# Router logits computed expert-major in PSUM bank 7, copied to SBUF and transposed back, with new semaphores between the tensor and scalar engines

A Trainium2 kernel in raw Bass, reviewed for correctness before it was run.

## The reference

~~~python
import numpy as np
import jax
import jax.numpy as jnp
def _softmax(x, axis=-1):
    return jax.nn.softmax(x, axis=axis)
def _gelu(x):
    return jax.nn.gelu(x, approximate=True)
def _silu(x):
    return jax.nn.silu(x)
def _sigmoid(x):
    return jax.nn.sigmoid(x)
def _layernorm(x, axis=-1, eps=1e-05):
    m = jnp.mean(x, axis=axis, keepdims=True)
    v = jnp.var(x, axis=axis, keepdims=True)
    return (x - m) / jnp.sqrt(v + eps)
def _scatter_add(tgt, idx, src, axis=0):
    return tgt.at[idx].add(src)
def _segment_sum(src, seg, n):
    return jax.ops.segment_sum(src, seg, n)
kernel_name = 'mk_seq_preln_d1_jaxref_r4_a699bd'
def setup_inputs(seed: int=0):
    np.random.seed(seed)
    _w = jnp.asarray
    def _L0_attn_setup():
        import jax, jax.numpy as jnp
        import numpy as np
        from jax import lax
        DIM = 256
        B, N = (4, 1024)
        def _rmsnorm(x, gamma):
            scale = jnp.asarray(x.shape[-1], x.dtype) ** 0.5
            norm = jnp.sqrt(jnp.sum(x * x, axis=-1, keepdims=True))
            return x / jnp.maximum(norm, 1e-12) * scale * gamma
        key = jax.random.key(seed)
        k1, k2 = jax.random.split(key)
        x = jax.random.normal(k1, (B, N, DIM), dtype=jnp.float32)
        w_qkva = jax.random.normal(k2, (3 * DIM, DIM), dtype=jnp.float32) * DIM ** (-0.5)
        gamma = jnp.ones((DIM,), dtype=jnp.float32)
        return {'x': x, 'w_qkva': w_qkva, 'gamma': gamma}
    _L0_attn_in = _L0_attn_setup()
    def _L0_ffn_setup():
        import jax, jax.numpy as jnp
        import numpy as np
        B, L, M = (4, 512, 256)
        G, E = (8, 8)
        CAP_FACTOR = 2.0
        def _ffn_size(m, widening=8.0):
            f = int(widening * m) * 2 // 3
            return f + (8 - f) % 8
        H = _ffn_size(M)
        def _gating_top2(logits, C):
            Gd, Sd, Ed = logits.shape
            raw = jax.nn.softmax(logits, axis=-1)
            idx1 = jnp.argmax(raw, axis=-1)
            m1 = jax.nn.one_hot(idx1, Ed, dtype=logits.dtype)
            gate1 = jnp.sum(raw * m1, axis=-1)
            rest = raw * (1.0 - m1)
            idx2 = jnp.argmax(rest, axis=-1)
            m2 = jax.nn.one_hot(idx2, Ed, dtype=logits.dtype)
            gate2 = jnp.sum(rest * m2, axis=-1)
            p1 = jnp.cumsum(m1, axis=-2) - m1
            m1 = m1 * (p1 < C).astype(m1.dtype)
            p1 = jnp.sum(p1 * m1, axis=-1)
            m1_flat = jnp.sum(m1, axis=-1)
            m1_count = jnp.sum(m1, axis=-2)
            p2 = jnp.cumsum(m2, axis=-2) - m2 + m1_count[:, None, :]
            m2 = m2 * (p2 < C).astype(m2.dtype)
            p2 = jnp.sum(p2 * m2, axis=-1)
            m2_flat = jnp.sum(m2, axis=-1)
            gate1 = gate1 * m1_flat
            gate2 = gate2 * m2_flat
            c1 = (gate1[..., None] * jax.nn.one_hot(idx1, Ed, dtype=jnp.float32))[..., None] * jax.nn.one_hot(p1.astype(jnp.int32), C, dtype=jnp.float32)[:, :, None, :]
            c2 = (gate2[..., None] * jax.nn.one_hot(idx2, Ed, dtype=jnp.float32))[..., None] * jax.nn.one_hot(p2.astype(jnp.int32), C, dtype=jnp.float32)[:, :, None, :]
            combine = (c1 + c2).astype(logits.dtype)
            dispatch = (combine != 0).astype(logits.dtype)
            return (dispatch, combine)
        key = jax.random.key(seed)
        k0, k1, k2, k3, k4 = jax.random.split(key, 5)
        return {'inputs': jax.random.normal(k0, (B, L, M), jnp.float32), 'router_w': jax.random.normal(k1, (M, E), jnp.float32) * 0.02, 'w0_kernel': jax.random.normal(k2, (E, M, H), jnp.float32) * 0.02, 'w1_kernel': jax.random.normal(k3, (E, M, H), jnp.float32) * 0.02, 'wo_kernel': jax.random.normal(k4, (E, H, M), jnp.float32) * 0.02}
    _L0_ffn_in = _L0_ffn_setup()
    _d = {'L0_attn_x': _L0_attn_in['x'], 'L0_attn_w_qkva': _L0_attn_in['w_qkva'], 'L0_attn_gamma': _L0_attn_in['gamma'], 'L0_ffn_router_w': _L0_ffn_in['router_w'], 'L0_ffn_w0_kernel': _L0_ffn_in['w0_kernel'], 'L0_ffn_w1_kernel': _L0_ffn_in['w1_kernel'], 'L0_ffn_wo_kernel': _L0_ffn_in['wo_kernel']}
    _x0 = _d['L0_attn_x']
    _d['L0_attn_x'] = jax.random.normal(jax.random.fold_in(jax.random.key(seed), 1), (8, 1024, 256), dtype=_x0.dtype)
    del _x0
    return _d
def reference(L0_attn_x, L0_attn_w_qkva, L0_attn_gamma, L0_ffn_router_w, L0_ffn_w0_kernel, L0_ffn_w1_kernel, L0_ffn_wo_kernel):
    def _L0_attn_ref(x, w_qkva, gamma):
        import jax, jax.numpy as jnp
        import numpy as np
        from jax import lax
        DIM = 256
        B, N = (4, 1024)
        def _rmsnorm(x, gamma):
            scale = jnp.asarray(x.shape[-1], x.dtype) ** 0.5
            norm = jnp.sqrt(jnp.sum(x * x, axis=-1, keepdims=True))
            return x / jnp.maximum(norm, 1e-12) * scale * gamma
        h = _rmsnorm(x, gamma)
        qkva = jnp.einsum('bnd,ed->bne', h, w_qkva)
        q, kv, a = jnp.split(qkva, 3, axis=-1)
        a = jax.nn.sigmoid(a)
        def binary_operator(e_i, e_j):
            a_i, kv_i = e_i
            a_j, kv_j = e_j
            return (a_j * a_i, a_j * kv_i + kv_j)
        _, y = lax.associative_scan(binary_operator, (a, kv), axis=1)
        return q * y
    def _L0_ffn_ref(inputs, router_w, w0_kernel, w1_kernel, wo_kernel):
        import jax, jax.numpy as jnp
        import numpy as np
        B, L, M = (4, 512, 256)
        G, E = (8, 8)
        CAP_FACTOR = 2.0
        def _ffn_size(m, widening=8.0):
            f = int(widening * m) * 2 // 3
            return f + (8 - f) % 8
        H = _ffn_size(M)
        def _gating_top2(logits, C):
            Gd, Sd, Ed = logits.shape
            raw = jax.nn.softmax(logits, axis=-1)
            idx1 = jnp.argmax(raw, axis=-1)
            m1 = jax.nn.one_hot(idx1, Ed, dtype=logits.dtype)
            gate1 = jnp.sum(raw * m1, axis=-1)
            rest = raw * (1.0 - m1)
            idx2 = jnp.argmax(rest, axis=-1)
            m2 = jax.nn.one_hot(idx2, Ed, dtype=logits.dtype)
            gate2 = jnp.sum(rest * m2, axis=-1)
            p1 = jnp.cumsum(m1, axis=-2) - m1
            m1 = m1 * (p1 < C).astype(m1.dtype)
            p1 = jnp.sum(p1 * m1, axis=-1)
            m1_flat = jnp.sum(m1, axis=-1)
            m1_count = jnp.sum(m1, axis=-2)
            p2 = jnp.cumsum(m2, axis=-2) - m2 + m1_count[:, None, :]
            m2 = m2 * (p2 < C).astype(m2.dtype)
            p2 = jnp.sum(p2 * m2, axis=-1)
            m2_flat = jnp.sum(m2, axis=-1)
            gate1 = gate1 * m1_flat
            gate2 = gate2 * m2_flat
            c1 = (gate1[..., None] * jax.nn.one_hot(idx1, Ed, dtype=jnp.float32))[..., None] * jax.nn.one_hot(p1.astype(jnp.int32), C, dtype=jnp.float32)[:, :, None, :]
            c2 = (gate2[..., None] * jax.nn.one_hot(idx2, Ed, dtype=jnp.float32))[..., None] * jax.nn.one_hot(p2.astype(jnp.int32), C, dtype=jnp.float32)[:, :, None, :]
            combine = (c1 + c2).astype(logits.dtype)
            dispatch = (combine != 0).astype(logits.dtype)
            return (dispatch, combine)
        Bb, Ll, Mm = inputs.shape
        S = Bb * Ll // G
        x = inputs.reshape(G, S, Mm)
        logits = jnp.einsum('GSM,ME->GSE', x, router_w)
        cap = int(CAP_FACTOR * S / E)
        C = (cap + 3) // 4 * 4
        dispatch, combine = _gating_top2(logits, C)
        expert_inputs = jnp.einsum('GSEC,GSM->EGCM', dispatch, x)
        layer_w0 = jnp.einsum('EGCM,EMH->EGCH', expert_inputs, w0_kernel)
        layer_w1 = jnp.einsum('EGCM,EMH->EGCH', expert_inputs, w1_kernel)
        hidden = jax.nn.gelu(layer_w0, approximate=True) * layer_w1
        expert_outputs = jnp.einsum('EGCH,EHM->EGCM', hidden, wo_kernel)
        out = jnp.einsum('EGCM,GSEC->GSM', expert_outputs, combine)
        return out.reshape(Bb, Ll, Mm)
    x = L0_attn_x
    x = x + _L0_attn_ref(_layernorm(x, axis=-1), L0_attn_w_qkva, L0_attn_gamma)
    x = x + _L0_ffn_ref(_layernorm(x, axis=-1), L0_ffn_router_w, L0_ffn_w0_kernel, L0_ffn_w1_kernel, L0_ffn_wo_kernel)
    return x
_drawn_inputs = setup_inputs
def setup_inputs(seed=0):
    import zlib
    import numpy as np
    out = dict(_drawn_inputs(seed))
    spreads = {'L0_attn_gamma': (1.0, 0.2)}
    factors = {'L0_ffn_router_w': 8.0,
     'L0_ffn_w0_kernel': 8.0,
     'L0_ffn_w1_kernel': 8.0,
     'L0_ffn_wo_kernel': 8.0}
    for name, (base, spread) in spreads.items():
        noise = np.random.default_rng([zlib.crc32(name.encode()), seed]).standard_normal(out[name].shape)
        drawn = base * np.exp(spread * noise) if base else spread * noise
        out[name] = jnp.asarray(drawn.astype(out[name].dtype))
    for name, factor in factors.items():
        out[name] = (out[name] * factor).astype(out[name].dtype)
    return out
~~~

## The kernel before

This version passed the check below.

Parts that the change does not touch are left out, as marked.

~~~python
from contextlib import ExitStack
import numpy as np
import concourse.bass as bass
from concourse import mybir
F32 = mybir.dt.float32
F32R = mybir.dt.float32r
BF16 = mybir.dt.bfloat16
I32 = mybir.dt.int32
ALU = mybir.AluOpType
ACT = mybir.ActivationFunctionType
AXX = mybir.AxisListType.X
P = 128
PREPARE = (5, 7)
LN_EPS = 1e-5
NORM_MIN = 1e-12
FREE_MUL = 2
FREE_DOWN = 3
FREE_ROWS = 2
class Turn:
    def __init__(self, value):
        self.value = value
    def plus(self, n):
# ... lines 23 to 31 left out
class Chain:
# ... lines 33 to 40 left out
    def end(self):
        assert self.n == self.per, (self.n, self.per)
def lines(ap):
    return ap.rearrange("p (i q c) -> p q i c", q=4, c=4)
def build(nc, x_in, w_qkva, gamma_in, router_in, w0_in, w1_in, wo_in, out):
    G, S, D = x_in.shape
    E, _, H = w0_in.shape
    CAP = (2 * S // E + 3) // 4 * 4
    KD = D // P
    TILES = S // P
    HT = TILES // 2
    T = HT * P
    NCH = 3 * D // P
    HC = -(-H // P)
    HLAST = H - (HC - 1) * P
    REC = 8
    RING = 4
    GT1, GT2, EX1, TOK, SRC = range(5)
    ESLOTS = G * CAP
    NSLOT = E * ESLOTS
    FT = ESLOTS // T
    FJ = T // P
    NTOK = G * S
    UCOL = 2 * KD * P
    WCOL = UCOL + D
    STAGES = 4
    XSLOTS = 3
    XG = TILES * D
    LEAD = 96
    AHEAD = 12
    assert (G, KD, TILES, FT, T, FJ) == (8, 2, 8, 4, 512, 4) and E * 16 <= P
    slots = nc.dram_tensor("slots", [NSLOT + 4 * S, REC], F32, kind="Internal").ap()
    x2_rows = [nc.dram_tensor(f"x2_rows{t}", [2 * S + 1, D], F32, kind="Internal").ap() for t in range(FT)]
    out_rows = out.rearrange("g s c -> (g s) c")
    with ExitStack() as ctx:
        def sb(name, shape, dt=F32):
            return ctx.enter_context(nc.sbuf_tensor(name, shape, dt))
        def sem(name):
            return ctx.enter_context(nc.semaphore(name))
        xring = sb("xring", [P, XSLOTS * XG])
# ... lines 81 to 95 left out
        z = sb("z", [P, 2, KD, T])
        x2nT = sb("x2nT", [P, KD, T])
        whi = sb("whi", [P, HC, UCOL], F32R)
        wlo = sb("wlo", [P, HC, UCOL], F32R)
        wo = sb("wo", [P, HC, 2, D], F32R)
        stage = sb("stage", [P, STAGES, WCOL])
        hhi = sb("hhi", [P, 3, T], F32R)
        hlo = sb("hlo", [P, 3, T], F32R)
        ident = sb("ident", [P, P])
        before = sb("before", [P, P], BF16)
        ones = sb("ones", [P, P], BF16)
        router = sb("router", [P, KD, E])
        gamma = sb("gamma", [P, KD])
        halves = sb("halves", [P, 2, HT])
        rank = sb("rank", [P, E])
        dump = sb("dump", [P, 2, 2 * TILES])
        tokid = sb("tokid", [P, TILES])
        expert_no = sb("expert_no", [P, 1])
        st1 = sb("st1", [P, 2, HT, 6])
        mv1 = sb("mv1", [P, 2, HT, 2])
        ve1 = sb("ve1", [P, 2, HT])
# ... lines 117 to 137 left out
        sloti = sb("sloti", [P, RING, 2, TILES], I32)
        part = sb("part", [P, FJ, D])
        gsel = sb("gsel", [P, 2, FJ])
        gslot = sb("gslot", [P, 2, FJ])
        records = sb("records", [P, RING, TILES, REC])
        slot_records = sb("slot_records", [P, FT, FJ, REC])
        fill = sb("fill", [P, 2, FJ, REC])
        zero = sb("zero", [P, D // P])
        wraw = rows[:, 0].rearrange("p j c -> p (j c)")[:, 0:NCH * D].rearrange("p (c d) -> p c d", c=NCH)
        ysb = xring[:, 0:2 * FJ * D].rearrange("p (b j c) -> p b j c", b=2, j=FJ)
        gel = sig
        hf = y[:, 0]
        bank = [ctx.enter_context(nc.psum_tensor(f"bank{i}", [P, 512], F32)) for i in range(8)]
        tA = bank[0:2]
        pa, pkv, pq = bank[2], bank[3], bank[4]
        tC = bank[5:7]
        lg = bank[7][:, 0:TILES * E]
        cum = bank[7][:, 128:128 + 2 * (TILES + 1) * E].rearrange("p (k t e) -> p k t e", k=2, e=E)
        tot = cum[:, 0, TILES, :]
        tr = bank[0]
        yb = [bank[4], bank[1], bank[5], bank[7]]
        def in_drain(e, t):
            return e == 0 and t < 2
        KEPT = range(5, HC)
        SPARE = {5: 0, 6: 1, 7: 2}
        assert (HC, KEPT[-1], UCOL) == (11, 10, T)
        def final(e, t):
            return e == E - 1 and t == FT - 1
        def h_high(e, t, hc):
            if final(e, t) and hc in SPARE:
                return whi[:, SPARE[hc], :]
            return hhi[:, hc % 3, :]
        def h_low(e, t, hc):
            if final(e, t) and hc in SPARE:
                return wlo[:, SPARE[hc], :]
            return hlo[:, hc % 3, :]
        WQ_ORDER = (1, 2, 0)
        def wq_raw(n):
            return (bank[5], bank[6], bank[4])[n][:, :].rearrange("p (k c) -> p k c", k=KD)
        def wq_part(w, n):
            return w[:, :, WQ_ORDER[n] * D:(WQ_ORDER[n] + 1) * D]
        def up_gate(e, t, hc):
            return bank[2] if (HC * t + hc) % 2 == 0 or in_drain(e, t) else bank[6]
        def up_value(e, t, hc):
            return bank[3]
        def y_half(e, t, j):
            if in_drain(e, t):
                return yb[j // 2][:, (j % 2) * D:(j % 2 + 1) * D]
            return yb[j][:, 0:D]
        def bank_user(e, t, hc):
            c = HC * t + hc
            return c - 1 if in_drain(e, t) or (e, t, hc) == (0, 2, 0) else c - 2
        x_loaded = [sem(f"x_loaded{h}") for h in range(2)]
        consts_loaded = sem("consts_loaded")
        wq_loaded = sem("wq_loaded")
        consts_made = sem("consts_made")
        fill_made = sem("fill_made")
        emptied = sem("emptied")
        x2_stored = [sem(f"x2_stored{h}") for h in range(2)]
        records_loaded = [sem(f"records_loaded{t}") for t in range(FT)]
        norm_first = sem("norm_first")
        wq_first = sem("wq_first")
        wq_t = sem("wq_t")
        wq_hi = sem("wq_hi")
        wq_lo = sem("wq_lo")
        consts_raw = sem("consts_raw")
# ... lines 204 to 221 left out
        back = sem("back")
        x1_done = sem("x1_done")
        stats2 = sem("stats2")
        pow2 = sem("pow2")
        fac2 = sem("fac2")
        norm2 = sem("norm2")
        x1_stored = [sem(f"x1_stored{h}") for h in range(2)]
        t2 = sem("t2")
        x2nT_done = sem("x2nT_done")
        logits = sem("logits")
        shifted = sem("shifted")
        exps = sem("exps")
        masks = sem("masks")
        counted = sem("counted")
        cum_read = sem("cum_read")
        routed = sem("routed")
        scattered = [[sem(f"scattered{h}{p}") for p in range(2)] for h in range(2)]
        w_staged = [sem(f"w_staged{i}") for i in range(STAGES)]
        w_hi0 = sem("w_hi0")
# ... lines 241 to 262 left out
        def xslot(g, h, j, n=1):
            at = (g.value % XSLOTS) * XG + (h * HT + j) * D
            return xring[:, bass.ds(at, n * D)]
        def pipeline(stage_fn):
            for i in range(-2, G):
                stage_fn(Turn(i))
        before_last, last_group = Turn(G - 2), Turn(G - 1)
        SCATTERED = 16 * 2 * HT
        def wait_scattered(eng, g, h):
# ... lines 272 to 297 left out
        def _(sync):
            def ring_half(g, h):
                at = (g.value % XSLOTS) * XG + h * HT * D
                return xring[:, bass.ds(at, HT * D)].rearrange("p (j c) -> p j c", j=HT)
            def load_x(g, h):
                if g.value >= XSLOTS:
# ... lines 304 to 321 left out
            def store_x2(g, h):
                wait(sync, norm2, g, 2, h + 1)
                wait(sync, x2_stored[h], g, 16, 0)
                at = g.parity * S + h * T
                sync.dma_start(x2_rows[g.value // 2][at:at + T, :].rearrange("(j p) c -> p j c", p=P),
                               rows[:, g.parity, h * HT:(h + 1) * HT, :]).then_inc(x2_stored[h], 16)
            def empty_slots():
                tile_slots = slots[0:NSLOT, :].rearrange("(e t p j) c -> t p e (j c)", e=E, t=FT, j=FJ)
                for t in range(FT):
                    src = fill[:, t // 2, :, :].rearrange("p j c -> p (j c)")
                    sync.dma_start(tile_slots[t], src.unsqueeze(1).to_broadcast([P, E, FJ * REC])).then_inc(emptied, 16)
                    sync.dma_start(x2_rows[t][2 * S:2 * S + 1, :].rearrange("o (p c) -> p (o c)", p=P),
                                   zero[:, :]).then_inc(emptied, 16)
            load_x(Turn(0), 0)
            sync.dma_start(wraw, w_qkva.rearrange("(c p) d -> p c d", p=P)).then_inc(wq_loaded, 16)
            sync.dma_start(gamma[:, :], gamma_in.rearrange("(k p) -> p k", p=P),
                           allow_slow_non_contiguous=True).then_inc(consts_loaded, 16)
            load_x(Turn(0), 1)
            sync.dma_start(router[:, :, :], router_in.rearrange("(k p) e -> p k e", p=P)).then_inc(consts_loaded, 16)
            load_x(Turn(1), 0)
            load_x(Turn(1), 1)
            for hc in range(STAGES):
                weight_loads(sync, 0, hc)
            load_x(Turn(2), 0)
            load_x(Turn(2), 1)
            sync.wait_ge(fill_made, 1)
            empty_slots()
            def step(i):
                for h in range(2):
                    store_x1(i.plus(-1), h)
                    store_x2(i.plus(-1), h)
                    if i.value + 2 < G:
                        load_x(i.plus(2), h)
            def load_records(e, t):
                if e == 0:
# ... lines 357 to 381 left out
            def expert(e, last):
                for t in range(FT):
                    if e > 0 and t == 0:
                        load_records(e, FT - 1)
                    elif t > 0 and not last:
                        load_records(e + 1, t - 1)
                    if t == FT - 1 and not last:
                        for hc in range(HC):
                            sync.wait_ge(w_split, HC * e + HC + chunk_before(hc) + 1)
                            weight_loads(sync, e + 1, hc)
            experts(sync, expert)
            sync.wait_ge(added, 16 * FJ * FT * E)
        @block.gpsimd
        def _(pool):
            pool.sem_inc(rows_free, FREE_ROWS)
            pool.memset(ident[:, :], 0.0).then_inc(consts_raw, 1)
            pool.memset(before[:, :], 1.0).then_inc(consts_raw, 1)
            pool.wait_ge(consts_raw, 2)
            pool.affine_select(out=ident[:, :], in_=ident[:, :], compare_op=ALU.not_equal, fill=1.0, base=0,
                               pattern=[[-1, P]], channel_multiplier=1)
            pool.affine_select(out=before[:, :], in_=before[:, :], compare_op=ALU.is_gt, fill=0.0, base=0,
                               pattern=[[1, P]], channel_multiplier=-1)
            pool.memset(halves[:, :, :], -0.5)
            pool.memset(ones[:, :], 1.0)
            pool.memset(records[:, :, :, :], 0.0).then_inc(consts_raw, 1)
# ... lines 407 to 465 left out
            PER_STEP = 6
            left = PER_STEP * (G - 4) + 12
            def step(i):
                A, C = (live(i, n) for n in (1, -1))
# ... lines 470 to 527 left out
        def _(act):
# ... lines 529 to 546 left out
            def split1(g, h):
                if g.value == 0:
                    act.wait_ge(consts_loaded, 32)
                wait(act, t1, g, 2, h + 1)
                for k in range(KD):
                    act.activation(xThi[:, h, k, :], tA[k][:, :], ACT.Copy, scale=gamma[:, k:k + 1]).then_inc(split_hi, 1)
            def normalise2(g, h):
                wait(act, fac2, g, 2, h + 1)
                wait(act, x2_stored[h], g, 16, -16)
                wait(act, t2, g, 2, h - 3)
                for j in range(HT):
                    last = act.activation(rows[:, g.parity, h * HT + j, :], xslot(g, h, j), ACT.Identity,
                                          bias=nb2[:, h, j:j + 1], scale=sc2[:, h, j:j + 1])
                last.then_inc(norm2, 1)
            def read_t2(g, h):
                wait(act, t2, g, 2, h + 1)
                wait(act, logits, g, 2, h)
                for k in range(KD):
                    act.activation(x2nT[:, k, :], tC[k][:, :], ACT.Copy).then_inc(x2nT_done, 1)
            def exponent(g):
                wait(act, shifted, g, 1, 1)
                act.activation(ex[:, :, :], dl[:, :, :], ACT.Exp).then_inc(exps, 1)
            def projection_weights(n):
                act.wait_ge(wq_t, n + 1)
                act.activation(wq_part(wThi, n), wq_raw(n), ACT.Copy).then_inc(wq_hi, 1)
            def first_weights(hc):
                staged(act, 0, hc)
                act.activation(whi[:, hc, :], stage[:, hc % STAGES, 0:UCOL], ACT.Copy)
                act.activation(wo[:, hc, 0, :], stage[:, hc % STAGES, UCOL:WCOL], ACT.Copy).then_inc(w_hi0, 1)
            def prepare(e, t, k):
                act.wait_ge(ft, KD * FT * e + KD * t + k + 1)
                act.activation(xThi[:, t % 2, k, :], tr[:, :], ACT.Copy).then_inc(fx_hi, 1)
            def step(i):
                A, B, C, Dg = live(i, 1), live(i, 0), live(i, -1), live(i, -2)
                first = first_chunks.get(i.value, ())
                if i.value == -1:
# ... lines 583 to 586 left out
                    normalise1(Turn(0), 1)
                    sigmoid(Turn(0), 0, 0)
                    first_weights(0)
                    return
                if B:
                    split1(i, 1)
                if B and i.value > 0:
                    sigmoid(i, 0, 0)
                if Dg:
                    exponent(i.plus(-2))
                if B:
                    sigmoid(i, 0, 1)
                if C:
                    normalise2(i.plus(-1), 0)
                if A:
                    normalise1(i.plus(1), 0)
                if B:
                    sigmoid(i, 1, 0)
                if A:
                    split1(i.plus(1), 0)
                if i.value == G - 1:
                    wait(act, q_done, i, 4, 2)
                    prepare(0, 0, 0)
                if C:
                    read_t2(i.plus(-1), 0)
                    normalise2(i.plus(-1), 1)
                if B:
                    sigmoid(i, 1, 1)
                if i.value == G - 1:
                    prepare(0, 0, 1)
                if C:
                    read_t2(i.plus(-1), 1)
                if A:
                    normalise1(i.plus(1), 1)
                for hc in first:
                    first_weights(hc)
            pipeline(step)
            act.wait_ge(scan_done, 4 * G)
            def drain(t, hc):
                if (t, hc) == (0, 1):
                    exponent(before_last)
                if (t, hc) == (0, 7):
                    normalise2(last_group, 0)
                if (t, hc) == (0, 8):
                    read_t2(last_group, 0)
                if (t, hc) == (0, 9):
                    normalise2(last_group, 1)
                if (t, hc) == (0, 10):
                    read_t2(last_group, 1)
                if (t, hc) == (1, 1):
                    exponent(last_group)
            def next_weights(e, hc):
                staged(act, e + 1, hc)
                act.wait_ge(down, HC * FT * e + HC * (FT - 1) + hc + 1 + FREE_DOWN)
                act.activation(whi[:, hc, :], stage[:, hc % STAGES, 0:UCOL], ACT.Copy)
                act.activation(wo[:, hc, 0, :], stage[:, hc % STAGES, UCOL:WCOL], ACT.Copy).then_inc(w_hi, 1)
            def expert(e, last):
                for t in range(FT):
                    fetch = t == FT - 1 and not last
                    for hc in range(HC):
                        n = P if hc < HC - 1 else HLAST
# ... lines 648 to 652 left out
                        user = c - 3 if hc >= 3 else c - hc - HC + max(q for q in range(HC) if q % 3 == hc)
                        if final(e, t) and hc in KEPT:
                            user = c - 6
                        if not (final(e, t) and hc in SPARE):
                            act.wait_ge(down, HC * FT * e + user + 1 + FREE_DOWN)
                        act.activation(h_high(e, t, hc)[0:n, :], hf[0:n, hc % 2, :], ACT.Copy).then_inc(h_hi, 1)
                        if hc in PREPARE and (t < FT - 1 or not last):
                            prepare(*(e, t + 1) if t < FT - 1 else (e + 1, 0), PREPARE.index(hc))
                        if e == 0:
                            drain(t, hc)
                        if fetch and hc >= 3:
                            next_weights(e, hc - 3)
                        if e > 0 and t == 0 and hc < 3:
                            next_weights(e - 1, HC - 3 + hc)
                    act.wait_ge(gate_done, FT * e + t + 1)
# ... lines 668 to 691 left out
        def _(dve):
# ... lines 693 to 697 left out
            MIN_VAR = LN_EPS * NORM_MIN ** 2 / D
# ... lines 699 to 740 left out
            def residual(g, h, m):
                wait(dve, back, g, 2, h + 1)
                at = xslot(g, h, 2 * m, 2)
                ins = dve.tensor_tensor(at, at, tC[m][:, :], ALU.add)
                if m == 1:
                    ins.then_inc(x1_done, 1)
# ... lines 747 to 759 left out
                dve.tensor_scalar(ve2[:, h, :], mv2[:, h, :, 1], LN_EPS, None, ALU.add).then_inc(stats2, 1)
            def factors2(g, h):
                wait(dve, pow2, g, 2, h + 1)
                dve.scalar_tensor_tensor(out=nb2[:, h, :], in0=mv2[:, h, :, 0], scalar=-1.0, in1=sc2[:, h, :],
                                         op0=ALU.mult, op1=ALU.mult).then_inc(fac2, 1)
            def over_experts(ap):
                return ap.unsqueeze(2).to_broadcast([P, TILES, E])
            def flat(ap):
                return ap.rearrange("p t e -> p (t e)")
            lg3 = lg.rearrange("p (t e) -> p t e", e=E)
            ranks = rank[:, :].unsqueeze(1).to_broadcast([P, TILES, E])
            first_mask, second_mask = mask[:, 0, 0:TILES, :], mask[:, 1, 0:TILES, :]
            def choose(g, a, b):
                for n in range(a, b):
                    choice(g, n)
            def choice(g, n):
                k, p = (0, raw) if n < 10 else (1, ex)
                if n == 0:
                    wait(dve, logits, g, 2, 2)
                elif n == 2:
                    wait(dve, exps, g, 1, 1)
                else:
                    wait(dve, choose_chain, g, 14, 1 if n == 1 else n - 1)
                if n == 0:
                    dve.reduce_max(mx[:, :], lg3, AXX).then_inc(choose_chain, 1)
                elif n == 1:
                    dve.tensor_tensor(dl[:, :, :], lg3, over_experts(mx[:, :]), ALU.subtract).then_inc(shifted, 1)
                elif n == 2:
                    dve.reduce_sum(sm[:, :], ex[:, :, :], AXX).then_inc(choose_chain, 1)
# ... lines 789 to 892 left out
            def first_steps():
# ... lines 894 to 900 left out
                variance_half(Turn(0), 1)
                dve.wait_ge(consts_loaded, 32)
                for k in range(KD):
                    split1(Turn(0), 0, k)
# ... lines 905 to 910 left out
            def step(i):
# ... lines 912 to 976 left out
                scan(i, 1, 0)
                if Dg:
                    place(back2, 0, 4)
                outputs(i, 1, 0)
                if i.value == 0:
                    factors_half(ahead, 1)
                if C:
                    factors2(back1, 1)
                if Dg:
                    place(back2, 4, 5)
                if A:
                    split1(ahead, 0, 0)
                if Dg:
                    place(back2, 5, 7)
                if A:
                    split1(ahead, 0, 1)
                if i.value == G - 1:
                    gates(0, 0)
                    prepare(0, 0, 0)
                if Dg:
                    place(back2, 7, 8)
                if S:
                    statistics1(first, 0, 0, 2)
                if Dg:
                    place(back2, 8, 9)
                if S:
                    statistics1(first, 0, 2, HT)
                if Dg:
                    place(back2, 9, 12)
                if S:
                    spread1(first, 0)
                scan(i, 1, 1)
                for hc in first_chunks.get(i.value - 1, ()):
                    first_weights(hc)
                if i.value == G - 1:
                    prepare(0, 0, 1)
                outputs(i, 1, 1)
            first_steps()
            for i in range(G):
                step(Turn(i))
            def drain(t, hc):
                if (t, hc) == (0, 0):
                    choose(before_last, 0, 2)
                if (t, hc) == (0, 2):
                    residual(last_group, 0, 0)
                    choose(before_last, 2, 3)
                    residual(last_group, 0, 1)
                    choose(before_last, 3, 4)
                if (t, hc) == (0, 3):
                    for j in range(HT):
                        statistics2(last_group, 0, j)
                        if j < HT - 1:
                            choose(before_last, 4 + j, 5 + j)
                if (t, hc) == (0, 4):
                    spread2(last_group, 0)
                    choose(before_last, 7, 8)
                    variance2(last_group, 0)
                    residual(last_group, 1, 0)
                    choose(before_last, 8, 9)
                    residual(last_group, 1, 1)
                if (t, hc) == (0, 5):
                    choose(before_last, 9, 10)
                if (t, hc) == (0, 6):
                    factors2(last_group, 0)
                    for j in range(HT):
                        statistics2(last_group, 1, j)
                        if j < HT - 1:
                            choose(before_last, 10 + j, 11 + j)
                if (t, hc) == (0, 7):
                    spread2(last_group, 1)
                    choose(before_last, 13, 14)
                    variance2(last_group, 1)
                if (t, hc) == (0, 8):
                    choose(before_last, 14, 16)
                    factors2(last_group, 1)
                if (t, hc) == (0, 9):
                    place(before_last, 0, 4)
                if (t, hc) == (0, 10):
                    place(before_last, 4, 12)
                if (t, hc) == (1, 0):
                    choose(last_group, 0, 2)
                if (t, hc) == (1, 2):
                    choose(last_group, 2, 9)
                if (t, hc) == (1, 3):
                    choose(last_group, 9, 16)
                if (t, hc) == (1, 5):
                    place(last_group, 0, 4)
                if (t, hc) == (1, 6):
                    place(last_group, 4, 12)
            def rows_out(e, t):
                dve.wait_ge(rows_free, FT * e + t + 1)
                for j in range(FJ):
                    dve.wait_ge(part_done, FJ * (FT * e + t - 2) + j + 1)
                    dve.scalar_tensor_tensor(out=ysb[:, t % 2, j, :], in0=y_half(e, t, j),
                                             scalar=gslot[:, t % 2, j:j + 1], in1=part[:, j, :],
                                             op0=ALU.mult, op1=ALU.add).then_inc(y_read, 1)
            def next_weights(e, hc):
# ... lines 1074 to 1078 left out
            def expert(e, last):
                for t in range(FT):
                    fetch = t == FT - 1 and not last
                    for hc in range(HC):
                        n = P if hc < HC - 1 else HLAST
# ... lines 1084 to 1091 left out
                        if e == 0:
                            drain(t, hc)
                        if hc == PREPARE[0] and t < FT - 1:
                            gates(e, t + 1)
                        elif hc == PREPARE[0] and not last:
                            in_gate.begin(Turn(e), FT)
                            in_gate.link(dve.tensor_scalar(expert_no[:, :], expert_no[:, :], 1.0, None, ALU.add))
# ... lines 1099 to 1109 left out
        def _(pe):
            pe.sem_inc(down, FREE_DOWN)
            pe.wait_ge(consts_made, 1)
            PARTS = ((0, 0), (0, 1), (1, 0))
            PROJECTED = ((0, 0), (1, 0), (0, 1))
            def third(g, h, ch, part):
                n = 2 * h + ch
                if (g.value, n) == (0, 0):
                    pe.wait_ge(wq_lo, ("kv", "a", "q").index(part) + 1)
                if (g.value, n, part) == (0, 0, "kv"):
                    pe.wait_ge(split_hi, 2)
# ... lines 1121 to 1134 left out
            def project(dst, which, h, ch, parts=(0, 3)):
                cols = slice((which * KD + ch) * P, (which * KD + ch + 1) * P)
                for m in range(*parts):
                    wp, xp = PROJECTED[m]
                    for k in range(KD):
                        last = pe.matmul(lines(dst[:, :]), (wThi, wTlo)[wp][:, k, cols],
                                         lines((xThi, xTlo)[xp][:, h, k, :]),
                                         start=m == 0 and k == 0, stop=m == 2 and k == KD - 1)
                return last
            def transpose1(g, h):
# ... lines 1145 to 1149 left out
                for j in range(HT):
                    if (g.value, h, j) == (0, 0, 2):
                        pe.wait_ge(norm1, 1)
                    for k in range(KD):
                        last = pe.transpose(tA[k][:, j * P:(j + 1) * P], xn[:, j, k * P:(k + 1) * P], ident[:, :])
                last.then_inc(t1, 1)
            def transpose_back(g, h):
# ... lines 1157 to 1161 left out
                for j in range(HT):
                    for k in range(KD):
                        at = (j % 2) * D + k * P
                        last = pe.transpose(tC[j // 2][:, at:at + P], z[:, h, k, j * P:(j + 1) * P], ident[:, :])
                last.then_inc(back, 1)
            def transpose2(g, h):
# ... lines 1168 to 1171 left out
                    wait(pe, x2nT_done, g, 4, 2)
                for j in range(HT):
                    for k in range(KD):
                        last = pe.transpose(tC[k][:, j * P:(j + 1) * P], rows[:, g.parity, h * HT + j, k * P:(k + 1) * P], ident[:, :])
                last.then_inc(t2, 1)
            def route(g, h):
                wait(pe, x2nT_done, g, 4, 2 * h + 2)
                if (g.value, h) == (0, 0):
                    pe.wait_ge(consts_loaded, 32)
                wait(pe, cum_read, g, 1, 0)
                for j in range(HT):
                    for k in range(KD):
                        at = (h * HT + j) * E
                        last = pe.matmul(lg[:, at:at + E], x2nT[:, k, j * P:(j + 1) * P], router[:, k, :],
                                         start=k == 0, stop=k == KD - 1)
                last.then_inc(logits, 1)
            def count(g):
                wait(pe, masks, g, 1, 1)
                pe.matmul(cum, before[:, :], mask[:, :, :, :], start=True, stop=False)
                for t in range(TILES):
                    rest = TILES - t
                    last = pe.matmul(cum[:, :, t + 1:TILES + 1, :], ones[:, :],
                                     mask[:, :, t:t + 1, :].to_broadcast([P, 2, rest, E]),
                                     start=False, stop=t == TILES - 1)
                last.then_inc(counted, 1)
            pe.wait_ge(wq_loaded, 16)
            for n in range(3):
                for k in range(KD):
                    for c in range(KD):
                        last = pe.transpose(wq_raw(n)[:, k, c * P:(c + 1) * P],
                                            wraw[:, KD * WQ_ORDER[n] + c, k * P:(k + 1) * P], ident[:, :])
                last.then_inc(wq_t, 1)
            def prepare(e, t, k):
# ... lines 1205 to 1209 left out
                for j in range(FJ):
                    last = pe.transpose(tr[:, j * P:(j + 1) * P], rows2[:, p, j, k * P:(k + 1) * P], ident[:, :])
                last.then_inc(ft, 1)
            def step(i):
                A, B, C, Dg = live(i, 1), live(i, 0), live(i, -1), live(i, -2)
                if i.value == -1:
                    transpose1(Turn(0), 0)
                    for n in range(10):
                        pe.transpose(bank[7][:, 0:P], ident[:, :], ident[:, :])
                    return
                if not B:
                    return
                if C:
                    transpose_back(i.plus(-1), 0)
                third(i, 0, 0, "kv")
                if i.value > 0:
                    transpose1(i, 1)
                third(i, 0, 0, "a")
                if Dg:
                    route(i.plus(-2), 1)
                third(i, 0, 0, "q")
                if i.value == 0:
                    transpose1(i, 1)
                third(i, 0, 1, "a")
                if C:
                    transpose_back(i.plus(-1), 1)
                third(i, 0, 1, "kv")
                third(i, 0, 1, "q")
                third(i, 1, 0, "a")
                third(i, 1, 0, "kv")
                if A:
                    transpose1(i.plus(1), 0)
                if i.value == G - 1:
                    wait(pe, split_lo, i, 4, 4)
                    prepare(0, 0, 0)
                third(i, 1, 0, "q")
                if C:
                    transpose2(i.plus(-1), 0)
                if Dg:
                    count(i.plus(-2))
                third(i, 1, 1, "a")
                if C:
                    route(i.plus(-1), 0)
                third(i, 1, 1, "kv")
                if i.value == G - 1:
                    prepare(0, 0, 1)
                if C:
                    transpose2(i.plus(-1), 1)
                third(i, 1, 1, "q")
            pipeline(step)
            def drain(t, hc):
                if (t, hc) == (0, 0):
                    route(before_last, 1)
                if (t, hc) == (0, 1):
                    transpose_back(last_group, 0)
                if (t, hc) == (0, 3):
                    transpose_back(last_group, 1)
                if (t, hc) == (0, 8):
                    transpose2(last_group, 0)
                if (t, hc) == (0, 9):
                    count(before_last)
                if (t, hc) == (0, 10):
                    route(last_group, 0)
                    transpose2(last_group, 1)
                if (t, hc) == (1, 0):
                    route(last_group, 1)
                if (t, hc) == (1, 4):
                    count(last_group)
            pe.wait_ge(w_split0, HC)
            def up_chunk(e, t, hc):
                c = HC * t + hc
                if t == 0:
                    pe.wait_ge(w_split, HC * e + hc + 1)
                if hc == 0:
                    pe.wait_ge(fx_lo, KD * FT * e + KD * (t + 1))
                user = bank_user(e, t, hc)
# ... lines 1286 to 1291 left out
                for m, (wp, xp) in enumerate(PARTS):
                    for k in range(KD):
                        at = k * P
                        last = pe.matmul(lines(up_gate(e, t, hc)[:, :]), (whi, wlo)[wp][:, hc, at:at + P],
                                         lines((xThi, xTlo)[xp][:, t % 2, k, :]),
                                         start=m == 0 and k == 0, stop=m == 2 and k == KD - 1)
                last.then_inc(up0, 1)
                if (e, t, hc) == (0, 0, 0):
# ... lines 1300 to 1302 left out
                for m, (wp, xp) in enumerate(PARTS):
                    for k in range(KD):
                        at = (KD + k) * P
                        last = pe.matmul(lines(up_value(e, t, hc)[:, :]), (whi, wlo)[wp][:, hc, at:at + P],
                                         lines((xThi, xTlo)[xp][:, t % 2, k, :]),
                                         start=m == 0 and k == 0, stop=m == 2 and k == KD - 1)
                last.then_inc(up1, 1)
            def down_block(e, t, hc, j):
# ... lines 1311 to 1365 left out
_INS = ["L0_attn_x", "L0_attn_w_qkva", "L0_attn_gamma", "L0_ffn_router_w", "L0_ffn_w0_kernel", "L0_ffn_w1_kernel",
        "L0_ffn_wo_kernel"]
def kernel(**inputs):
# ... lines 1369 to 1374 left out
    for name in _INS:
        a = _np.ascontiguousarray(inputs[name])
        arrays[f"in_{name}"] = a
        args.append(nc.dram_tensor(f"in_{name}", a.shape, _mybir.dt.from_np(a.dtype), kind="ExternalInput").ap())
    out = nc.dram_tensor("out_0", arrays["in_L0_attn_x"].shape, F32, kind="ExternalOutput").ap()
# ... lines 1380 to 1383 left out
~~~

## The change

The router product is turned round. The router weights, padded to 32 columns, become the stationary operand and 128 tokens stream past, so four token tiles land in the four partition quadrants of one [128, 128] PSUM block, `lgT`. The scalar engine copies that block to SBUF, and one transpose per half brings the logits back token-major for the top-2 choice. This replaces narrow matmuls of eight output columns, each with its own 128-column weight load, and the copy and transpose sit behind other work in the pipeline.

~~~diff
--- before.py
+++ after.py
@@ -67,8 +67,9 @@
     XSLOTS = 3
     XG = TILES * D
     LEAD = 96
     AHEAD = 12
+    QUAD = 32
     assert (G, KD, TILES, FT, T, FJ) == (8, 2, 8, 4, 512, 4) and E * 16 <= P
     slots = nc.dram_tensor("slots", [NSLOT + 4 * S, REC], F32, kind="Internal").ap()
     x2_rows = [nc.dram_tensor(f"x2_rows{t}", [2 * S + 1, D], F32, kind="Internal").ap() for t in range(FT)]
     out_rows = out.rearrange("g s c -> (g s) c")
@@ -103,9 +104,9 @@
         hlo = sb("hlo", [P, 3, T], F32R)
         ident = sb("ident", [P, P])
         before = sb("before", [P, P], BF16)
         ones = sb("ones", [P, P], BF16)
-        router = sb("router", [P, KD, E])
+        router = sb("router", [P, KD, QUAD])
         gamma = sb("gamma", [P, KD])
         halves = sb("halves", [P, 2, HT])
         rank = sb("rank", [P, E])
         dump = sb("dump", [P, 2, 2 * TILES])
@@ -146,14 +147,19 @@
         wraw = rows[:, 0].rearrange("p j c -> p (j c)")[:, 0:NCH * D].rearrange("p (c d) -> p c d", c=NCH)
         ysb = xring[:, 0:2 * FJ * D].rearrange("p (b j c) -> p b j c", b=2, j=FJ)
         gel = sig
         hf = y[:, 0]
+        by_expert = part[:, 0, 0:P]
+        LOGIT_ROWS = (HT - 1) * QUAD + E
         bank = [ctx.enter_context(nc.psum_tensor(f"bank{i}", [P, 512], F32)) for i in range(8)]
         tA = bank[0:2]
         pa, pkv, pq = bank[2], bank[3], bank[4]
         tC = bank[5:7]
-        lg = bank[7][:, 0:TILES * E]
-        cum = bank[7][:, 128:128 + 2 * (TILES + 1) * E].rearrange("p (k t e) -> p k t e", k=2, e=E)
+        lg = bank[7][:, 0:TILES * QUAD]
+        lgT = bank[7][:, 3 * P:4 * P]
+        at_cum = HT * QUAD + LOGIT_ROWS
+        cum = bank[7][:, at_cum:at_cum + 2 * (TILES + 1) * E].rearrange("p (k t e) -> p k t e", k=2, e=E)
+        assert at_cum + 2 * (TILES + 1) * E <= 3 * P
         tot = cum[:, 0, TILES, :]
         tr = bank[0]
         yb = [bank[4], bank[1], bank[5], bank[7]]
         def in_drain(e, t):
@@ -190,8 +196,9 @@
         x_loaded = [sem(f"x_loaded{h}") for h in range(2)]
         consts_loaded = sem("consts_loaded")
         wq_loaded = sem("wq_loaded")
         consts_made = sem("consts_made")
+        router_cleared = sem("router_cleared")
         fill_made = sem("fill_made")
         emptied = sem("emptied")
         x2_stored = [sem(f"x2_stored{h}") for h in range(2)]
         records_loaded = [sem(f"records_loaded{t}") for t in range(FT)]
@@ -227,8 +234,10 @@
         norm2 = sem("norm2")
         x1_stored = [sem(f"x1_stored{h}") for h in range(2)]
         t2 = sem("t2")
         x2nT_done = sem("x2nT_done")
+        logits_t = sem("logits_t")
+        logits_copied = sem("logits_copied")
         logits = sem("logits")
         shifted = sem("shifted")
         exps = sem("exps")
         masks = sem("masks")
@@ -336,9 +345,10 @@
             sync.dma_start(wraw, w_qkva.rearrange("(c p) d -> p c d", p=P)).then_inc(wq_loaded, 16)
             sync.dma_start(gamma[:, :], gamma_in.rearrange("(k p) -> p k", p=P),
                            allow_slow_non_contiguous=True).then_inc(consts_loaded, 16)
             load_x(Turn(0), 1)
-            sync.dma_start(router[:, :, :], router_in.rearrange("(k p) e -> p k e", p=P)).then_inc(consts_loaded, 16)
+            sync.wait_ge(router_cleared, 1)
+            sync.dma_start(router[:, :, 0:E], router_in.rearrange("(k p) e -> p k e", p=P)).then_inc(consts_loaded, 16)
             load_x(Turn(1), 0)
             load_x(Turn(1), 1)
             for hc in range(STAGES):
                 weight_loads(sync, 0, hc)
@@ -393,8 +403,9 @@
             sync.wait_ge(added, 16 * FJ * FT * E)
         @block.gpsimd
         def _(pool):
             pool.sem_inc(rows_free, FREE_ROWS)
+            pool.memset(router[:, :, :], 0.0).then_inc(router_cleared, 1)
             pool.memset(ident[:, :], 0.0).then_inc(consts_raw, 1)
             pool.memset(before[:, :], 1.0).then_inc(consts_raw, 1)
             pool.wait_ge(consts_raw, 2)
             pool.affine_select(out=ident[:, :], in_=ident[:, :], compare_op=ALU.not_equal, fill=1.0, base=0,
@@ -559,11 +570,14 @@
                                           bias=nb2[:, h, j:j + 1], scale=sc2[:, h, j:j + 1])
                 last.then_inc(norm2, 1)
             def read_t2(g, h):
                 wait(act, t2, g, 2, h + 1)
-                wait(act, logits, g, 2, h)
+                wait(act, logits_t, g, 2, h)
                 for k in range(KD):
                     act.activation(x2nT[:, k, :], tC[k][:, :], ACT.Copy).then_inc(x2nT_done, 1)
+            def copy_logits(g, h):
+                wait(act, logits_t, g, 2, h + 1)
+                act.activation(by_expert, lgT, ACT.Copy).then_inc(logits_copied, 1)
             def exponent(g):
                 wait(act, shifted, g, 1, 1)
                 act.activation(ex[:, :, :], dl[:, :, :], ACT.Exp).then_inc(exps, 1)
             def projection_weights(n):
@@ -592,8 +606,9 @@
                     split1(i, 1)
                 if B and i.value > 0:
                     sigmoid(i, 0, 0)
                 if Dg:
+                    copy_logits(i.plus(-2), 1)
                     exponent(i.plus(-2))
                 if B:
                     sigmoid(i, 0, 1)
                 if C:
@@ -611,8 +626,10 @@
                     read_t2(i.plus(-1), 0)
                     normalise2(i.plus(-1), 1)
                 if B:
                     sigmoid(i, 1, 1)
+                if C and B:
+                    copy_logits(i.plus(-1), 0)
                 if i.value == G - 1:
                     prepare(0, 0, 1)
                 if C:
                     read_t2(i.plus(-1), 1)
@@ -622,8 +639,10 @@
                     first_weights(hc)
             pipeline(step)
             act.wait_ge(scan_done, 4 * G)
             def drain(t, hc):
+                if (t, hc) == (0, 0):
+                    copy_logits(before_last, 1)
                 if (t, hc) == (0, 1):
                     exponent(before_last)
                 if (t, hc) == (0, 7):
                     normalise2(last_group, 0)
@@ -631,9 +650,12 @@
                     read_t2(last_group, 0)
                 if (t, hc) == (0, 9):
                     normalise2(last_group, 1)
                 if (t, hc) == (0, 10):
+                    copy_logits(last_group, 0)
                     read_t2(last_group, 1)
+                if (t, hc) == (1, 0):
+                    copy_logits(last_group, 1)
                 if (t, hc) == (1, 1):
                     exponent(last_group)
             def next_weights(e, hc):
                 staged(act, e + 1, hc)
@@ -765,9 +787,9 @@
             def over_experts(ap):
                 return ap.unsqueeze(2).to_broadcast([P, TILES, E])
             def flat(ap):
                 return ap.rearrange("p t e -> p (t e)")
-            lg3 = lg.rearrange("p (t e) -> p t e", e=E)
+            lg3 = lg.rearrange("p (t e) -> p t e", e=QUAD)[:, :, 0:E]
             ranks = rank[:, :].unsqueeze(1).to_broadcast([P, TILES, E])
             first_mask, second_mask = mask[:, 0, 0:TILES, :], mask[:, 1, 0:TILES, :]
             def choose(g, a, b):
                 for n in range(a, b):
@@ -1014,9 +1036,9 @@
             first_steps()
             for i in range(G):
                 step(Turn(i))
             def drain(t, hc):
-                if (t, hc) == (0, 0):
+                if (t, hc) == (0, 1):
                     choose(before_last, 0, 2)
                 if (t, hc) == (0, 2):
                     residual(last_group, 0, 0)
                     choose(before_last, 2, 3)
@@ -1052,9 +1074,9 @@
                 if (t, hc) == (0, 9):
                     place(before_last, 0, 4)
                 if (t, hc) == (0, 10):
                     place(before_last, 4, 12)
-                if (t, hc) == (1, 0):
+                if (t, hc) == (1, 1):
                     choose(last_group, 0, 2)
                 if (t, hc) == (1, 2):
                     choose(last_group, 2, 9)
                 if (t, hc) == (1, 3):
@@ -1177,15 +1199,19 @@
             def route(g, h):
                 wait(pe, x2nT_done, g, 4, 2 * h + 2)
                 if (g.value, h) == (0, 0):
                     pe.wait_ge(consts_loaded, 32)
+                for k in range(KD):
+                    for j in range(HT):
+                        last = pe.matmul(lgT[j * QUAD:(j + 1) * QUAD, :], router[:, k, :],
+                                         x2nT[:, k, j * P:(j + 1) * P], start=k == 0, stop=k == KD - 1)
+                last.then_inc(logits_t, 1)
+            def route_back(g, h):
+                wait(pe, logits_copied, g, 2, h + 1)
                 wait(pe, cum_read, g, 1, 0)
-                for j in range(HT):
-                    for k in range(KD):
-                        at = (h * HT + j) * E
-                        last = pe.matmul(lg[:, at:at + E], x2nT[:, k, j * P:(j + 1) * P], router[:, k, :],
-                                         start=k == 0, stop=k == KD - 1)
-                last.then_inc(logits, 1)
+                at = h * HT * QUAD
+                pe.transpose(lg[:, at:at + LOGIT_ROWS], by_expert[0:LOGIT_ROWS, :],
+                             ident[0:LOGIT_ROWS, 0:LOGIT_ROWS]).then_inc(logits, 1)
             def count(g):
                 wait(pe, masks, g, 1, 1)
                 pe.matmul(cum, before[:, :], mask[:, :, :, :], start=True, stop=False)
                 for t in range(TILES):
@@ -1227,8 +1253,10 @@
                 third(i, 0, 0, "a")
                 if Dg:
                     route(i.plus(-2), 1)
                 third(i, 0, 0, "q")
+                if Dg:
+                    route_back(i.plus(-2), 1)
                 if i.value == 0:
                     transpose1(i, 1)
                 third(i, 0, 1, "a")
                 if C:
@@ -1254,14 +1282,16 @@
                 if i.value == G - 1:
                     prepare(0, 0, 1)
                 if C:
                     transpose2(i.plus(-1), 1)
+                    route_back(i.plus(-1), 0)
                 third(i, 1, 1, "q")
             pipeline(step)
             def drain(t, hc):
                 if (t, hc) == (0, 0):
                     route(before_last, 1)
                 if (t, hc) == (0, 1):
+                    route_back(before_last, 1)
                     transpose_back(last_group, 0)
                 if (t, hc) == (0, 3):
                     transpose_back(last_group, 1)
                 if (t, hc) == (0, 8):
@@ -1271,9 +1301,12 @@
                 if (t, hc) == (0, 10):
                     route(last_group, 0)
                     transpose2(last_group, 1)
                 if (t, hc) == (1, 0):
+                    route_back(last_group, 0)
                     route(last_group, 1)
+                if (t, hc) == (1, 1):
+                    route_back(last_group, 1)
                 if (t, hc) == (1, 4):
                     count(last_group)
             pe.wait_ge(w_split0, HC)
             def up_chunk(e, t, hc):
~~~

## The check

The check is the build for the chip, then a run in the instruction-level simulator with its race detector on. The run must end, and the outputs must be finite and agree with the reference within bounds. The ways it can end:

A. it passes
B. a data race: two accesses to the same memory (SBUF, PSUM or DRAM) that nothing orders, a PSUM bank conflict among them
C. a semaphore race: a wait that different increments can meet, or an increment or clear that is not ordered with a wait and can change what the wait sees
D. deadlock or hang: instructions wait on each other for ever, whether the build finds the cycle, the simulator stops, or the run times out
E. NaN or inf turns up in an output or on the way
F. wrong values: finite, but they differ from the reference by more than the check allows
G. a read of memory that was never written or still holds another tile's data, or an access out of bounds
H. the build refuses the kernel: no space, an operand or instruction that the hardware rules do not allow, or a check of the builder such as low-precision accumulation
I. the chip stops the program with an error

## The review, before the run

**Layout.** `LOGIT_ROWS` is 3·32+8 = 104. The transposes write columns 0–103 and 128–231 of bank 7. `at_cum` is 232, `cum` ends at 376 and `lgT` starts at 384, so no bytes overlap. `lg3` reads column 32t+e, which is where the transpose puts tile t, expert e. Safe.

**Accumulation bits.** `route` loops k outside j. Each `start=True` clears bank 7 for one quadrant only, because `lgT[j*QUAD:(j+1)*QUAD, :]` is one quadrant. The k=1 matmul finds its bits set. `count` runs unbroken on the tensor engine. Safe.

**Uninitialised reads.** Router columns 8–31 are zeroed under `router_cleared`, which the sync queue awaits before loading columns 0–7. The tensor engine waits for `consts_loaded` 32, so it is ordered after both. All 128 partitions of `lgT` are written before the copy. Safe.

**by_expert.** It is a single buffer. `copy_logits(g, 1)` waits for `logits_t` 2g+2, and that `route` follows `route_back(g, 0)` on the tensor engine, so the earlier read is finished. The buffer aliases `part[:, 0, 0:P]`. `part_done` counts from `FT * e + t - 2`, so `part` appears to be produced only from t=2 of expert 0. If the omitted drain code relies on zeros in `part`, values would be wrong. That is a smaller doubt.

**Counts.** `logits_t`, `logits_copied` and `logits` each rise by two per group. The waits 2g+h, 2g+h+1 and 2g+2 match. `read_t2` now protects `x2nT` with `logits_t`, which is the last reader.

**Deadlock.** In a step, `route_back(i-2, 1)` needs only the copy placed before `exponent`. `route_back(i-1, 0)` needs a copy placed before `read_t2(i-1, 1)` and a `cum_read` from an earlier part of the vector program. In the drain, the tensor engine at (1,1) needs the scalar engine past (1,0). That in turn needs down block 9, which a down lag of two chunks satisfies. The vector engine's `choose` moved to (0,1) and (1,1) to match.

**Bank 7 sharing: least trusted.** The old `route` had `wait(pe, cum_read, g, 1, 0)` ahead of its matmuls. The wait was not needed to protect `lg`: `count(g-1)` waits for `masks`, which comes after the last `lg` read. Placed in `route`, it kept the tensor engine out of bank 7 while the vector engine still read `cum` of the previous group.

The wait now stands only in `route_back`. `route(g, 0)` therefore writes `lgT` in bank 7 with nothing between it and those reads. In step i the tensor engine runs `count(i-2)`, `third(i, 1, 1, "a")`, then `route(i-1, 0)`. The vector engine runs `scan(i, 1, 0)`, then `place(back2, 0, 4)`, which reads `cum` after `counted`.

The remaining wait in `route` is `x2nT_done`, from `read_t2(i-1, 0)`. The scalar engine reaches it through `t2` and `logits_t`, and no visible wait on that path names `cum_read`. The `third` call appears to need only the sigmoid that frees its bank. With i=2, `route(1, 0)` may run while `cum` of group 0 is being read. The old code required `cum_read` ≥ 1 there.

The drain has the same shape: `count(before_last)` at (0,9), then `route(last_group, 0)` at (0,10), against `place(before_last, …)`.

Disjoint columns do not help. The Trainium skill's page "PSUM — Partial Sum Buffer" says two engines may not use the same bank and quadrant at once, whatever the address. `lgT` covers all four quadrants. `copy_logits(g, 0)` adds a scalar read of the same bank.

**Build and numerics.** The router grows by 192 bytes per partition. Output starts at partitions 0, 32, 64 and 96 are legal for these 32-partition slices of `lgT`. The fp32 transpose moves values unchanged.

Chances: A 19%, B 64%, C 1%, D 5%, E 1%, F 5%, G 1%, H 3%, I 1%.

Forecast: B

## The result

The version failed with a data race.

~~~text
PsumBankConflict: PSUM bank conflict (core 0): PE WRITE(bank7) and the earlier DVE READ(bank7) both use PSUM bank 7, partitions 0-31, and nothing orders them: the earlier instruction is DVE instruction #184 and engine PE is only synchronized with DVE instructions through #181. Two engines may not access one 2048-byte PSUM bank within the same 32-partition quadrant at the same time, reads included and whether or not their bytes overlap (here partitions 0-127 on DVE and 0-31 on PE): the bank is one single-ported RAM per partition and the hardware does not arbitrate. On trn2 the NEFF runs to completion and NRT reports TRAINIUM_NC_ERROR_TYPE_PSUM_COLLISION (NRT_EXEC_COMPLETED_WITH_ERR, code 1004), a colliding read can return corrupted data and a colliding Activation or DVE write is mostly dropped; measured for every pairing of a PE write, an Activation read or write and a DVE read or write in one block, clean across quadrants and across banks. Order the two with a semaphore wait, or put them on different banks. (neuron-cc's scheduler fences such pairs, in a pass concourse does not run; Tile serializes the accesses to each PSUM bank.)
Prior Instruction I-5480 : DVE TensorTensor out=[dt.float32@pos_set:[[128, 128], [1, 64]]] in=[dt.float32@bank7_set+232:[[512, 128], [1, 64]], dt.bfloat16@mask_set:[[144, 128], [1, 64]]] op=AluOpType.mult 
Current Instruction I-9430 :  PE Matmult wait:S[x2nT_done]>=6 out=[dt.float32@bank7_set+384:[[512, 32], [1, 128]]] in=[dt.float32@x2nT_set:[[1024, 128], [1, 128]], dt.float32@router_set:[[64, 128], [1, 32]]] start_tensor_calc=True stop_tensor_calc=False tile_size=(128, 32) tile_position=(0, 0) 
~~~

## The repair

A later version passed the same check. Against the failing version:

~~~diff
--- before.py
+++ after.py
@@ -1194,26 +1194,26 @@
                     wait(pe, x2nT_done, g, 4, 2)
                 for j in range(HT):
                     for k in range(KD):
                         last = pe.transpose(tC[k][:, j * P:(j + 1) * P], rows[:, g.parity, h * HT + j, k * P:(k + 1) * P], ident[:, :])
                 last.then_inc(t2, 1)
             def route(g, h):
                 wait(pe, x2nT_done, g, 4, 2 * h + 2)
                 if (g.value, h) == (0, 0):
                     pe.wait_ge(consts_loaded, 32)
+                wait(pe, cum_read, g, 1, 0)
                 for k in range(KD):
                     for j in range(HT):
                         last = pe.matmul(lgT[j * QUAD:(j + 1) * QUAD, :], router[:, k, :],
                                          x2nT[:, k, j * P:(j + 1) * P], start=k == 0, stop=k == KD - 1)
                 last.then_inc(logits_t, 1)
             def route_back(g, h):
                 wait(pe, logits_copied, g, 2, h + 1)
-                wait(pe, cum_read, g, 1, 0)
                 at = h * HT * QUAD
                 pe.transpose(lg[:, at:at + LOGIT_ROWS], by_expert[0:LOGIT_ROWS, :],
                              ident[0:LOGIT_ROWS, 0:LOGIT_ROWS]).then_inc(logits, 1)
             def count(g):
                 wait(pe, masks, g, 1, 1)
                 pe.matmul(cum, before[:, :], mask[:, :, :, :], start=True, stop=False)
                 for t in range(TILES):
                     rest = TILES - t
                     last = pe.matmul(cum[:, :, t + 1:TILES + 1, :], ones[:, :],
~~~

## Which parts matter

Each of these was run through the same check:

- only the part of the repair at lines 1203 to 1203 (from `for k in range(KD):`) of the failing version: passed the check
- only the part of the repair at lines 1210 to 1210 (from `wait(pe, cum_read, g, 1, 0)`) of the failing version: failed with a data race, as before

## Why

**The fault.** For the routing, bank 7 holds three regions: `lg`, declared over columns 0–255 but written and read only within 0–231, `cum` in 232–375, and the new `lgT` in 384–511. The bytes in use do not overlap, but they share one bank and the same partitions.

Before the change, `route` had `wait(pe, cum_read, g, 1, 0)` ahead of its matmuls. No matmul of group g entered bank 7 until the vector engine had reported its `cum` reads of group g-1 done. The change split `route` in two and left this wait with the transpose into `lg`, in `route_back`. The new matmuls into `lgT`, which run earlier, lost it. `route` now waits only for `x2nT_done`, plus `consts_loaded` in its first call.

**How the message comes about.** The failing matmul has `wait:S[x2nT_done]>=6`. The wait is `wait(pe, x2nT_done, g, 4, 2 * h + 2)`, read as 4g + 2h + 2, so 6 means g=1, h=0. Its output is `bank7_set+384`, the first column of `lgT`, with 32 partitions at `tile_position=(0, 0)`. The two flags are `start_tensor_calc=True` and `stop_tensor_calc=False`. That is k=0, j=0 of `route(Turn(1), 0)`.

In `step`, that call is `route(i.plus(-1), 0)` at i=2. Of the calls of `count`, only `count(i.plus(-2))` for group 0 stands before it on the tensor engine; group 1's count comes in the next step. The vector read at `bank7_set+232` is 64 columns of `cum`, multiplied by `mask`, so it reads group 0's counts.

For g=1 the wait on `cum_read` would ask for 1, which is group 0's report. Without it, the tensor engine's other waits carry it only through vector instruction #181, and the read is #184. The checker needs no shared byte: bank 7, partitions 0–31, is enough.

Only h=0 is exposed. `route(g, 1)` follows `route_back(g, 0)` on the tensor engine, which holds the wait. For g=0 the wait asks for 0 and orders nothing.

**The repair.** The line that cures is the added `wait(pe, cum_read, g, 1, 0)` before `for k in range(KD):` in `route`. Run alone, with the old wait still in `route_back`, it passed.

Removing the wait from `route_back` does not cure. Run alone, that part failed with a data race as before. The removal is tidying: `route_back(g, h)` follows `route(g, h)` on the same engine, so it would wait a second time for the same value.

This is a true ordering and not a silenced check. The write starts only after the semaphore reports the reads. It also covers the scalar read of `lgT` in `copy_logits`, which waits for `logits_t` and therefore for a `route` that has already waited.

**Not settled.** The body of `place` and the increment of `cum_read` are in lines left out. That #184 sits in `place` is an inference. The drain has the same shape at (0, 9) and (0, 10), where `route(last_group, 0)` follows `count(before_last)` while the vector engine runs the calls of `place(before_last, …)`; the failing run stopped earlier, so a conflict there is not run. The cost in time of the earlier wait is not shown.

## On a chip

It can do harm if the two accesses overlap in time. The Trainium skill's page "PSUM — Partial Sum Buffer" reports that a TensorE write against a VectorE read in one bank and quadrant raises `PSUM_COLLISION`, disjoint columns included, that the run ends with status 1004 and that colliding reads mostly return wrong data; here that read takes the counts times `mask`, which by the reference's `p1 * m1` appears to feed the expert positions. Whether they would overlap on a chip depends on timing, which nothing shown measures.

## The review in hindsight

The review was right, and it named the group and the trip: "With i=2, `route(1, 0)` may run while `cum` of group 0 is being read." The tool's `x2nT_done>=6` and `bank7_set+232` confirm both.

The deciding step was to ask what the moved wait had protected. The review judged that it was not needed for `lg` and that its work had been to keep the tensor engine out of bank 7. It then looked for a new writer of that bank placed before the wait, and found `lgT`.

At least two statements went further than the printed code. "`place(back2, 0, 4)`, which reads `cum` after `counted`" and the claim that `masks` "comes after the last `lg` read" both rest on lines left out. The first agrees with the tool message; the second was not tested by any run. The remark that `third` "appears to need only the sigmoid" was marked as uncertain, and it left open that another wait might close the gap. The tool shows that the ordering stopped three vector instructions short of the read.

The smaller doubt about `by_expert` sharing memory with `part` came to nothing in the check: the repaired version passed with that alias in place.

## What to carry to other kernels

When a routine is split in two, list for each wait every access it was ordering, and put it ahead of the earliest of them that remains and of any new access that falls under the same duty. In PSUM, between two engines, the list goes by bank and 32-partition quadrant, not by address, so a new region in free columns of a bank inherits the ordering duties of that bank against other engines in every quadrant it covers. Check a new PSUM region against the reads and writes of its neighbours by other engines, one pipeline turn back as well as in the same turn.
